# A change to a kernel

A Trainium2 kernel in Tile for eight cores. Each change is traced through the code before it is run; then its result is given, and at the end why.

## The inputs

From the reference program:

~~~python
kernel_name = 'mk_conv_attn_hybrid_d2_conv_nchw256_52d0c3'
~~~

The reference program's inputs, by name, type and shape, before any split over the cores:

~~~text
x: bfloat16 [1, 256, 48, 48]
L0_conv_Wq: bfloat16 [256, 256]
L0_conv_bq: bfloat16 [256]
L0_conv_Wk: bfloat16 [256, 256]
L0_conv_bk: bfloat16 [256]
L0_conv_Wv: bfloat16 [256, 256]
L0_conv_bv: bfloat16 [256]
L0_conv_Wo: bfloat16 [256, 256]
L0_conv_bo: bfloat16 [256]
L1_attn_W0: bfloat16 [256, 256]
L1_attn_b0: bfloat16 [256]
L1_attn_Ws: bfloat16 [256, 64]
L1_attn_bs: bfloat16 [64]
L1_attn_Wqkv: bfloat16 [256, 768]
L1_attn_bqkv: bfloat16 [768]
L1_attn_Wout: bfloat16 [256, 256]
L1_attn_bout: bfloat16 [256]
L1_ffn_Wg: bfloat16 [256, 8]
L1_ffn_bg: bfloat16 [8]
L1_ffn_W1: bfloat16 [8, 256, 1024]
L1_ffn_b1: bfloat16 [8, 1024]
L1_ffn_W2: bfloat16 [8, 1024, 256]
L1_ffn_b2: bfloat16 [8, 256]
~~~

## The kernel

This version passes the check below. Parts that the changes do not touch are left out, as marked.

~~~python
import concourse.bass as bass
import concourse.tile as tile
from concourse import mybir
from concourse.masks import make_identity
ACT = mybir.ActivationFunctionType
ALU = mybir.AluOpType
AX = mybir.AxisListType
F32 = mybir.dt.float32
BF = mybir.dt.bfloat16
I32 = mybir.dt.int32
U32 = mybir.dt.uint32
PSUM = bass.MemoryType.PSUM
GROUPS = [list(range(8))]
NPX = 2304
T = 288
NQ = 1152
TT = 96
QT = 9
NSLOT = 81
SH = 256
XCH = ((0, 448, 288), (448, 704, 448), (1152, 704, 448), (1856, 448, 288))
def input_shard_spec():
    return {}
def kernel(tc, ins, outs):
    nc = tc.nc
    X = ins["x"].rearrange("a c h w -> (a c) (h w)")
    OUT = outs[0].rearrange("a c h w -> (a c) (h w)")
    w = {k: ins[k][:] for k in ins}
    def vec(name):
        return w[name].rearrange("(a n) -> a n", a=1)
    with tc.tile_pool(name="const", bufs=1) as cp, tc.tile_pool(name="work", bufs=1) as wk, tc.tile_pool(name="psT", bufs=1, space=PSUM) as pt:
        def pj(shape, dt=F32):
            return pt.tile(shape, dt, name="pj", tag="pj")
        dum = wk.tile([1, 2], F32, name="dum")
        nc.vector.memset(dum[:], 0.0)
        nc.scalar.activation(dum[:, 1:2], dum[:, 0:1], ACT.Exp)
        rows_e = cp.tile([6, 128], BF, name="rows_e")
        nc.scalar.dma_start(out=rows_e[0:2, :], in_=w["L0_conv_bk"].rearrange("(a n) -> a n", n=128))
        nc.scalar.dma_start(out=rows_e[2:6, :].rearrange("p (d n) -> p d n", d=2), in_=w["L0_conv_bq"].rearrange("(a b n) -> a b n", b=1, n=64).broadcast_to([4, 2, 64]))
        bvb = cp.tile([128, 256], BF, name="bvb")
        nc.scalar.dma_start(out=bvb[:], in_=vec("L0_conv_bv").broadcast_to([128, 256]))
        nhalf = cp.tile([128, 3, 1], F32, name="nhalf")
        nc.vector.memset(nhalf[:], -0.5)
        xs = cp.tile([128, 2, NPX], BF, name="xs")
        for off, n, a in XCH:
            nc.sync.dma_start(out=xs[:, :, off:off + n], in_=X[:, off:off + n].rearrange("(k p) n -> p k n", p=128))
        wz = cp.tile([128, 512], BF, name="wz")
        nc.vector.memset(wz[:], 0.0)
        idb = cp.tile([128, 128], BF, name="idb")
        make_identity(nc, idb[:])
        gm = cp.tile([128, 16, 8], F32, name="gm")
        nc.gpsimd.memset(gm[:], 0.125)
        nc.gpsimd.affine_select(out=gm[:], in_=gm[:], compare_op=ALU.is_ge, fill=0.0, base=0, pattern=[[-8, 16], [0, 8]], channel_multiplier=1)
        nc.gpsimd.affine_select(out=gm[:], in_=gm[:], compare_op=ALU.is_ge, fill=0.0, base=7, pattern=[[8, 16], [0, 8]], channel_multiplier=-1)
        def load2(name, n, eng):
            t = cp.tile([128, 2, n], BF, name="ld_" + name)
            eng.dma_start(out=t[:], in_=w[name].rearrange("(k p) n -> p k n", p=128))
            return t
        wk_n = load2("L0_conv_Wk", 256, nc.gpsimd)
        wq_n = load2("L0_conv_Wq", 256, nc.gpsimd)
        wv_n = load2("L0_conv_Wv", 256, nc.gpsimd)
        n_act = sum(c[2] for c in XCH)
        gmb = cp.tile([128, 128], F32, name="gmb")
        nc.gpsimd.tensor_scalar_mul(gmb[:], gm[:].rearrange("p a b -> p (a b)"), (NPX - n_act) / NPX)
        gmc = cp.tile([128, 128], F32, name="gmc")
        nc.gpsimd.tensor_scalar_mul(gmc[:], gm[:].rearrange("p a b -> p (a b)"), 1.0 / NPX)
        pid = nc.sync.partition_id()
        xc = cp.tile([128, 2, 2 * SH + T], BF, name="xc")
# ... lines 69 to 72 left out
        ones = cp.tile([128, 128], BF, name="ones")
        nc.gpsimd.memset(ones[:], 1.0)
        kvo = cp.tile([128, 2, 516], BF, name="kvo")
        kvs = cp.tile([128, 2, 516], BF, name="kvs")
        kvg = [cp.tile([128, 8, 516], BF, name="kvg%d" % i) for i in range(2)]
        def vview(t, i):
            return t[:, i, 256:516].rearrange("p (h d) -> p h d", h=4)
# ... lines 80 to 88 left out
        rows = cp.tile([66, 128], BF, name="rows")
        nc.sync.dma_start(out=rows[0:64, :], in_=w["L1_ffn_b1"].rearrange("e (a n) -> (e a) n", n=128))
        nc.sync.dma_start(out=rows[64:66, :], in_=w["L1_attn_b0"].rearrange("(a n) -> a n", n=128))
        def loadrow(name, n):
            t = cp.tile([1, n], BF, name="row_" + name)
            nc.sync.dma_start(out=t[:], in_=vec(name))
            return t
# ... lines 96 to 100 left out
        b2n = cp.tile([8, 256], BF, name="b2n")
        nc.sync.dma_start(out=b2n[:], in_=w["L1_ffn_b2"])
        w1 = cp.tile([128, 8, 2, 1024], BF, name="w1")
        w2 = cp.tile([128, 8, 8, 256], BF, name="w2")
        junk = wk.tile([128, 512], BF, name="junk")
        aacc = wk.tile([128, len(XCH), 2], F32, name="aacc")
        nblk = sum((n + 511) // 512 for _, n, _ in XCH)
        b0st = wk.tile([128, nblk, 6], F32, name="b0st")
        b1st = wk.tile([128, len(XCH), 6], F32, name="b1st")
        st = wk.tile([128, 4], F32, name="gst")
        blk = 0
        for c, (off, n, a) in enumerate(XCH):
            nc.scalar.activation(junk[:, 0:a], xs[:, 1, off:off + a], ACT.Copy, accum_out=aacc[:, c, 0:1])
            nc.scalar.activation(junk[:, 0:a], xs[:, 1, off:off + a], ACT.Square, accum_out=aacc[:, c, 1:2])
# ... lines 115 to 119 left out
        for h, b in enumerate((b0st, b1st)):
            nc.vector.bn_aggr(st[:, 2 * h:2 * h + 2], b[:])
            nc.vector.scalar_tensor_tensor(st[:, 2 * h + 1:2 * h + 2], st[:, 2 * h:2 * h + 1], st[:, 2 * h:2 * h + 1], st[:, 2 * h + 1:2 * h + 2], ALU.mult, ALU.add)
        xn = cp.tile([128, 2, 2 * SH + T], BF, name="xn")
        qd = cp.tile([128, QT, 4, 32], BF, name="qd")
        qdf = qd[:].rearrange("p t h n -> p (t h n)")
        wqT = cp.tile([128, 2, 256], BF, name="wqT")
        wkT = cp.tile([128, 2, 256], BF, name="wkT")
        wvT = cp.tile([128, 2, 256], BF, name="wvT")
        woT = cp.tile([128, 2, 256], BF, name="woT")
        w0T = cp.tile([128, 2, 256], BF, name="w0T")
        cole = cp.tile([128, 6], F32, name="cole")
        cols = cp.tile([128, 64], F32, name="cols")
        b0c = cp.tile([128, 2], BF, name="b0c")
        wsf = cp.tile([128, 2, 64], BF, name="wsf")
        bws = cp.tile([1, 64], BF, name="bws")
        bwsb = cp.tile([TT, 64], F32, name="bwsb")
        wq2 = cp.tile([128, 2, 768], BF, name="wq2")
        bq2r = cp.tile([1, 768], BF, name="bq2r")
        woutm = cp.tile([128, 2, 4, 256], BF, name="woutm")
        mask4 = cp.tile([128, 4, 64], BF, name="mask4")
        osb = wk.tile([128, QT, 64], BF, name="osb")
        sel = cp.tile([8, 8, 128], BF, name="sel")
        iot = cp.tile([TT, 8], F32, name="iot")
        idf = cp.tile([128, 128], F32, name="idf")
        with tc.tile_pool(name="psA", bufs=2, space=PSUM) as pa, tc.tile_pool(name="pexp", bufs=9) as pe:
            def big(shape=(128, 2, 512), dt=F32):
                return pa.tile(list(shape), dt, name="s", tag="s")
            def warm(n, ps):
                for _ in range(n):
                    nc.tensor.matmul(ps[:, 0, :], wz[:, 0:128], wz[:], start=True, stop=True)
            def transpose_w(dst, src, eng, ps):
                for co in range(2):
                    for ci in range(2):
                        nc.tensor.transpose(ps[:, ci, co * 128:(co + 1) * 128], src[:, co, ci * 128:(ci + 1) * 128], idb[:])
                eng(dst[:], ps[:])
            op = pa.tile([128, 3, 512], F32, name="o", tag="o", bufs=1)
            warm(13, big())
            nc.tensor.matmul(op[:, 1, 0:6], rows_e[:], idb[:6, :6], start=True, stop=True)
            nc.vector.tensor_copy(cole[:], op[:, 1, 0:6])
            transpose_w(wkT, wk_n, nc.scalar.copy, pj([128, 2, 256], BF))
            transpose_w(wqT, wq_n, nc.scalar.copy, big([128, 2, 256], BF))
            gps = op[:, 0, 0:4]
            for c in range(len(XCH) - 1):
                nc.tensor.matmul(gps[:, 2:4], gmc[:], aacc[:, c, :], start=c == 0, stop=False, skip_group_check=True)
            nc.tensor.matmul(gps[:, 0:2], gm[:].rearrange("p a b -> p (a b)"), st[:, 0:2], start=False, stop=True, skip_group_check=True)
            nc.tensor.matmul(gps[:, 2:4], gmb[:], st[:, 2:4], start=False, stop=False, skip_group_check=True)
            nc.tensor.matmul(gps[:, 2:4], gmc[:], aacc[:, len(XCH) - 1, :], start=False, stop=True, skip_group_check=True)
            gs = wk.tile([128, 2, 2], F32, name="gs")
            nc.vector.tensor_copy(gs[:].rearrange("p a b -> p (a b)"), gps)
            ve = wk.tile([128, 2, 1], F32, name="gve")
            nc.vector.tensor_tensor(ve[:], gs[:, :, 0:1], gs[:, :, 0:1], ALU.mult)
            nc.vector.scalar_tensor_tensor(ve[:], gs[:, :, 1:2], 1e-5, ve[:], ALU.add, ALU.subtract)
            gr = wk.tile([128, 2, 1], F32, name="gr")
            nc.gpsimd.tensor_tensor(gr[:], ve[:], nhalf[:, 0:2, :], ALU.pow)
            transpose_w(wvT, wv_n, nc.scalar.copy, pj([128, 2, 256], BF))
            warm(6, big())
            for h in range(2):
                nc.vector.tensor_scalar(xn[:, h], xc[:, h], gs[:, h, 0:1], gr[:, h, :], ALU.subtract, ALU.mult)
            def proj_k(ps, off, co):
                for k in range(2):
                    nc.tensor.matmul(ps, wkT[:, k, co * 128:(co + 1) * 128], xn[:, k, off:off + SH], start=k == 0, stop=k == 1)
            def evac_k(dst, ps, co, eng):
                out, in_ = dst[:, :, co * 128:(co + 1) * 128], ps.rearrange("p (a n) -> p a n", a=2)
                if eng is nc.scalar:
                    nc.scalar.activation(out, in_, ACT.Identity, bias=cole[:, co:co + 1])
                else:
                    eng.tensor_scalar_add(out, in_, cole[:, co:co + 1])
            def proj_v(dst, ps, off, i):
                for k in range(2):
                    nc.tensor.matmul(ps, xn[:, k, off + i * 128:off + (i + 1) * 128], wvT[:, k, :], start=k == 0, stop=k == 1)
                nc.vector.tensor_tensor(vview(dst, i)[:, :, 0:64], ps.rearrange("p (h d) -> p h d", h=4), bvb[:].rearrange("p (h d) -> p h d", h=4), ALU.add)
# ... lines 192 to 222 left out
            o = pa.tile([128, 3, 512], F32, name="o", tag="o", bufs=1)
            def key_tile(i):
                if i < 2:
                    return kvs[:, i, :]
                return kvg[(i - 2) // 8][:, (i - 2) % 8, :]
            def scores(n):
                s = big()
                runs = []
                for c in range(4):
                    u, j = divmod(4 * n + c, QT)
                    if runs and runs[-1][1] == u:
                        runs[-1][3] += 1
                    else:
                        runs.append([c, u, j, 1])
                for c, u, j, m in runs:
                    i, co = divmod(u, 2)
                    for r in range(2):
                        h = slice(r * 64, r * 64 + 64)
                        nc.tensor.matmul(s[:, r, c * 128:(c + m) * 128], key_tile(i)[h, co * 128:(co + 1) * 128], qdf[h, j * 128:(j + m) * 128], start=True, stop=True)
                return s
            held = []
            def pv(n, p):
                for r in range(2):
                    for c in range(4):
                        u, j = divmod(4 * n + c, QT)
                        i, co = divmod(u, 2)
                        v0 = 256 + (2 * co + r) * 65
                        if j >= 7:
                            held.append((p, r, c, u, j, i, v0))
                            continue
                        for g in range(2):
                            h = slice(g * 64, g * 64 + 64)
                            nc.tensor.matmul(o[:, g, j * 65:j * 65 + 65], p[h, r, c * 128:(c + 1) * 128], key_tile(i)[h, v0:v0 + 65], start=(u == 0 and r == 0 and j == 0), stop=(u == 35 and r == 1), skip_group_check=True)
                if len(held) >= 8 or n == NSLOT - 1:
                    for p, r, c, u, j, i, v0 in held:
                        nc.tensor.matmul(o[:, 2, (j - 7) * 65:(j - 6) * 65], p[:, r, c * 128:(c + 1) * 128], key_tile(i)[:, v0:v0 + 65], start=(u == 0 and r == 0 and j == 7), stop=(u == 35 and r == 1), skip_group_check=True)
                    held.clear()
            work = {}
            def wo_T():
                wop = wk.tile([128, 2, 256], BF, name="wop")
                for co in range(2):
                    nc.gpsimd.tensor_copy(wop[:, co, :].rearrange("p (m a d) -> p m a d", a=2, m=2), wo_n[:, co, :].rearrange("p (a m d) -> p m a d", a=2, m=2))
                ps = pj([128, 2, 256], BF)
                for co in range(2):
                    for m in range(2):
                        nc.tensor.transpose(ps[:, m, co * 128:(co + 1) * 128], wop[:, co, m * 128:(m + 1) * 128], idb[:])
                nc.vector.tensor_copy(woT[:], ps[:])
            def fold_s():
                ps = pj([128, 2, 64])
                for c in range(2):
                    for k in range(2):
                        nc.tensor.matmul(ps[:, c, :], w0T[:, k, c * 128:(c + 1) * 128], ws_n[:, k, :], start=k == 0, stop=k == 1)
                nc.vector.tensor_copy(wsf[:], ps[:])
            def fold_bs():
                ps = pj([1, 64])
                for k in range(2):
                    nc.tensor.matmul(ps[:], b0c[:, k:k + 1], ws_n[:, k, :], start=k == 0, stop=k == 1)
                nc.vector.tensor_tensor(bws[:], ps[:], bs_r[:], ALU.add)
                ps = pj([TT, 64])
                nc.tensor.matmul(ps[:], ones[0:1, 0:TT], bws[:], start=True, stop=True)
                nc.vector.tensor_copy(bwsb[:], ps[:])
            def fold_qkv(c, m):
                ps = pj([128, 384])
                for k in range(2):
                    nc.tensor.matmul(ps[:], w0T[:, k, c * 128:(c + 1) * 128], wqkv_n[:, k, m * 384:(m + 1) * 384], start=k == 0, stop=k == 1)
                nc.vector.tensor_copy(wq2[:, c, m * 384:(m + 1) * 384], ps[:])
            def fold_bq(m):
                ps = pj([1, 384])
                for k in range(2):
                    nc.tensor.matmul(ps[:], b0c[:, k:k + 1], wqkv_n[:, k, m * 384:(m + 1) * 384], start=k == 0, stop=k == 1)
                nc.vector.tensor_tensor(bq2r[:, m * 384:(m + 1) * 384], ps[:], bqkv_r[:, m * 384:(m + 1) * 384], ALU.add)
            def late_cols():
                ps = pj([128, 66], BF)
                nc.tensor.transpose(ps[:], rows[:], idb[:66, :66])
                nc.vector.tensor_copy(cols[:], ps[:, 0:64])
                nc.vector.tensor_copy(b0c[:], ps[:, 64:66])
            def late_const():
# ... lines 300 to 309 left out
                iot_i = cp.tile([TT, 8], I32, name="iot_i")
                nc.gpsimd.iota(iot_i[:], pattern=[[1, 8]], base=0, channel_multiplier=0)
                nc.gpsimd.tensor_copy(iot[:], iot_i[:])
            late = [late_cols, late_const, wo_T, lambda: transpose_w(w0T, w0_n, nc.vector.tensor_copy, pj([128, 2, 256], BF)), fold_s, fold_bs]
# ... lines 314 to 316 left out
            ss = {0: scores(0), 1: scores(1)}
            for n in range(NSLOT):
                p = pe.tile([128, 2, 512], BF, name="p")
                nc.scalar.activation(p[:], ss.pop(n)[:], ACT.Exp, scale=0.125)
                if n + 2 < NSLOT:
                    ss[n + 2] = scores(n + 2)
                pv(n, p)
                for f in work.get(n, ()):
                    f()
            rd = wk.tile([128, QT, 1], F32, name="rd")
            os_ = wk.tile([128, QT, 65], F32, name="os")
# ... lines 328 to 330 left out
            nc.scalar.copy(os_[:, 7:9].rearrange(f), o[:, 2, 0:130])
            nc.vector.reciprocal(rd[:], os_[:, :, 64:65])
            nc.vector.tensor_tensor(osb[:], os_[:, :, 0:64], rd[:].broadcast_to([128, QT, 64]), ALU.mult)
        with tc.tile_pool(name="psU", bufs=1, space=PSUM) as pu, tc.tile_pool(name="psB", bufs=2, space=PSUM) as pb, tc.tile_pool(name="ffn", bufs=4) as fp:
            def pm(shape, dt=F32):
                return pb.tile(shape, dt, name="m", tag="m", bufs=3)
            def copy2(k, dst, src):
                (nc.vector.tensor_copy, nc.scalar.copy)[k](dst, src)
            tt = [pj([TT, 512]), pu.tile([TT, 512], F32, name="pu", tag="pu")]
            def ti(i):
                return tt[i // 2][:, (i % 2) * 256:(i % 2) * 256 + 256]
            for i in range(3):
# ... lines 343 to 345 left out
            oT = wk.tile([128, 2, QT, 32], BF, name="oT")
# ... lines 347 to 355 left out
            def ln_stats(tag):
                st = wk.tile([TT, 3, 6], F32, name=tag + "st")
                mv = wk.tile([TT, 3, 2], F32, name=tag + "mv")
                r = wk.tile([TT, 3, 1], F32, name=tag + "r")
                for i in range(3):
                    nc.vector.bn_stats(st[:, i, :], ti(i))
                    nc.vector.bn_aggr(mv[:, i, :], st[:, i, :])
                nc.gpsimd.tensor_scalar_add(r[:], mv[:, :, 1:2], 1e-5)
                nc.gpsimd.tensor_tensor(r[:], r[:], nhalf[0:TT], ALU.pow)
                return mv, r
            def transpose_tokens(src, name):
                dst = wk.tile([128, 2, T], BF, name=name)
                for k in range(2):
                    ps = pm([128, T], BF)
                    for i in range(3):
                        nc.tensor.transpose(ps[:, i * TT:(i + 1) * TT], src[:, i, k * 128:(k + 1) * 128], idb[:TT, :TT])
                    copy2(k, dst[:, k, :], ps[:])
                return dst
            mv1, r1 = ln_stats("la")
            x1 = wk.tile([TT, 3, 256], BF, name="x1")
            for i in range(3):
                nc.vector.tensor_scalar(x1[:, i, :], ti(i), mv1[:, i, 0:1], None, ALU.subtract)
# ... lines 378 to 384 left out
            sl = wk.tile([TT, 3, 64], F32, name="sl")
            for i in range(3):
                nc.vector.scalar_tensor_tensor(sl[:, i, :], ps[:, i, :], r1[:, i, :], bwsb[:], ALU.mult, ALU.add)
            mx = wk.tile([TT, 3, 1], F32, name="mx")
            nc.vector.tensor_reduce(mx[:], sl[:], AX.X, ALU.max, negate=True)
            se = wk.tile([TT, 3, 64], BF, name="se")
            sm = wk.tile([TT, 3, 1], F32, name="sm")
            for i in range(3):
                nc.scalar.activation(se[:, i, :], sl[:, i, :], ACT.Exp, bias=mx[:, i, :], accum_out=sm[:, i, :])
            smr = wk.tile([TT, 3, 1], F32, name="smr")
            nc.vector.reciprocal(sm[:], sm[:])
            nc.vector.tensor_tensor(smr[:], sm[:], r1[:], ALU.mult)
            swr = wk.tile([TT, 3, 64], BF, name="swr")
            nc.vector.tensor_tensor(swr[:], se[:], smr[:].broadcast_to([TT, 3, 64]), ALU.mult)
            sw = wk.tile([TT, 3, 64], BF, name="sw")
# ... lines 400 to 407 left out
            zs = wk.tile([128, 192], BF, name="zs")
            nc.vector.tensor_copy(zs[:], zp[:].rearrange("p a b -> p (a b)"))
            zall = wk.tile([128, 8, 192], BF, name="zall")
            with tc.collective(replica_groups=GROUPS, shared_outs=[zall[:]], sems=1) as cc:
                (recv,) = cc.sems
                inc = cc.remote_dma_broadcast_einops(zall[:], zs[:], remote_sem=recv, repeat="R p f -> S p R f")
                cc.wait_inc(recv, inc, acquire=[zall[:]])
            swT = wk.tile([64, T], BF, name="swT")
            ps = pm([64, T], BF)
# ... lines 417 to 422 left out
            zb = wk.tile([128, 3, 64], BF, name="zb")
            nc.scalar.copy(zb[:], zsum[:])
            den = wk.tile([128, 64], F32, name="den")
            nc.vector.tensor_scalar_add(den[:], zsum[:, 2, :], 1e-9)
            rden = wk.tile([128, 1, 64], F32, name="rden")
            nc.vector.reciprocal(rden[:, 0, :], den[:])
            mr = wk.tile([128, 4, 64], F32, name="mr")
            nc.vector.tensor_tensor(mr[:], mask4[:], rden[:].broadcast_to([128, 4, 64]), ALU.mult)
            qk = pm([128, 6, 64])
            for n in (2, 3, 0, 1, 4, 5):
                for k in range(2):
                    nc.tensor.matmul(qk[:, n, :], wq2[:, k, n * 128:(n + 1) * 128], zb[:, k, :], start=k == 0, stop=False)
                nc.tensor.matmul(qk[:, n, :], bq2r[:, n * 128:(n + 1) * 128], zb[0:1, 2, :], start=False, stop=True)
            kT2 = wk.tile([128, 2, 64], BF, name="kT2")
            nc.vector.tensor_tensor(kT2[:], qk[:, 2:4, :], rden[:].broadcast_to([128, 2, 64]), ALU.mult)
            qm = wk.tile([128, 2, 4, 64], BF, name="qm")
            for n in range(2):
                nc.vector.tensor_tensor(qm[:, n], qk[:, n:n + 1, :].broadcast_to([128, 4, 64]), mr[:], ALU.mult)
            vT = wk.tile([128, 2, 64], BF, name="vT")
            nc.vector.tensor_tensor(vT[:], qk[:, 4:6, :], rden[:].broadcast_to([128, 2, 64]), ALU.mult)
            sc = pm([128, 4, 64])
# ... lines 444 to 446 left out
            smx = wk.tile([128, 4, 1], F32, name="smx")
            nc.vector.tensor_reduce(smx[:], sc[:], AX.X, ALU.max)
            sd = wk.tile([128, 4, 64], F32, name="sd")
# ... lines 450 to 452 left out
            sz = wk.tile([128, 4, 1], F32, name="sz")
            nc.vector.tensor_reduce(sz[:], sd[:], AX.X, ALU.add)
            nc.vector.reciprocal(sz[:], sz[:])
            sa = wk.tile([128, 4, 64], BF, name="sa")
            nc.vector.tensor_tensor(sa[:], sd[:], sz[:].broadcast_to([128, 4, 64]), ALU.mult)
            vw = wk.tile([128, 2, 2, 256], BF, name="vw")
            for g in range(2):
# ... lines 460 to 463 left out
                nc.scalar.copy(vw[:, g], ps[:])
            aT = wk.tile([128, 2, 128], BF, name="aT")
# ... lines 466 to 473 left out
            ms = wk.tile([64, 256], BF, name="ms")
# ... lines 475 to 477 left out
            mv2, r2 = ln_stats("lf")
            t1 = wk.tile([TT, 3, 256], F32, name="t1")
            for i in range(3):
                nc.scalar.copy(t1[:, i, :], ti(i))
            x2 = wk.tile([TT, 3, 256], BF, name="x2")
            for i in range(3):
                nc.vector.tensor_scalar(x2[:, i, :], ti(i), mv2[:, i, 0:1], r2[:, i, :], ALU.subtract, ALU.mult)
            x2T = transpose_tokens(x2, "x2T")
            accs = [pj([128, 512]), pu.tile([128, 512], F32, name="pu", tag="pu")]
            for c in range(2):
                for i in range(3):
                    nc.tensor.matmul(accs[c][:, i * TT:(i + 1) * TT], t1[:, i, c * 128:(c + 1) * 128], idf[:TT, :TT], start=i == 0, stop=False, skip_group_check=True)
# ... lines 490 to 494 left out
            lgs = wk.tile([TT, 3, 8], F32, name="lgs")
            nc.vector.tensor_copy(lgs[:], lg[:])
            t8 = wk.tile([TT, 3, 8], F32, name="t8")
            i8 = wk.tile([TT, 3, 8], U32, name="i8")
            for i in range(3):
                nc.vector.max_with_indices(t8[:, i, :], i8[:, i, :], lgs[:, i, :])
            i8f = wk.tile([TT, 3, 2], F32, name="i8f")
            nc.vector.tensor_copy(i8f[:], i8[:, :, 0:2])
            dlt = wk.tile([TT, 3, 1], F32, name="dlt")
            nc.vector.tensor_tensor(dlt[:], t8[:, :, 0:1], t8[:, :, 1:2], ALU.subtract)
            gw = wk.tile([TT, 3, 2], F32, name="gw")
# ... lines 506 to 508 left out
            wd0 = wk.tile([TT, 3, 8], F32, name="wd0")
            wd = wk.tile([TT, 3, 8], BF, name="wd")
# ... lines 511 to 517 left out
            wdT = wk.tile([8, T], BF, name="wdT")
            nc.vector.tensor_copy(wdT[:], wdp[:])
            wb = wk.tile([128, 8, T], BF, name="wb")
            for e in range(8):
# ... lines 522 to 526 left out
            def up(m):
                e, t = divmod(m, 8)
                hp = pb.tile([128, T], F32, name="hp", bufs=3)
                for k in range(2):
                    nc.tensor.matmul(hp[:], w1[:, e, k, t * 128:(t + 1) * 128], x2T[:, k, :], start=k == 0, stop=k == 1)
                hs = fp.tile([128, T], BF, name="hs")
                nc.scalar.activation(hs[:], hp[:], ACT.Gelu, bias=cols[:, m:m + 1])
                hw = fp.tile([128, T], BF, name="hw")
                nc.vector.tensor_tensor(hw[:], hs[:], wb[:, e, :], ALU.mult)
                return hw
            def down(m, hw):
                e, t = divmod(m, 8)
                for c in range(2):
                    nc.tensor.matmul(accs[c][:, 0:T], w2[:, e, t, c * 128:(c + 1) * 128], hw[:], start=False, stop=m == 63, skip_group_check=True)
# ... lines 541 to 547 left out
            fo = wk.tile([128, 2, T], BF, name="fo")
            nc.vector.tensor_copy(fo[:, 0, :], accs[0][:, 0:T])
            nc.scalar.copy(fo[:, 1, :], accs[1][:, 0:T])
            fall = wk.tile([128, 8, 2, T], BF, name="fall")
            with tc.collective(replica_groups=GROUPS, shared_outs=[fall[:]], sems=1) as cc:
                (recv,) = cc.sems
                inc = cc.remote_dma_broadcast_einops(fall[:].rearrange("p r c n -> p r (c n)"), fo[:].rearrange("p c n -> p (c n)"), remote_sem=recv, repeat="R p f -> S p R f")
                cc.wait_inc(recv, inc, acquire=[fall[:]])
# ... lines 556 to 558 left out
~~~

## The check

Each version is built for the chip and then run in the instruction-level simulator with its race detector on. The run must end, and the outputs must be finite and agree with the reference within bounds. A version can fail by a data race, a semaphore race, a deadlock, NaN or inf, wrong values, a read of memory that it has not written, or a refusal by the build. The simulator fills memory that was never written with NaN and refuses most reads of bytes that still belong to an earlier tile. Tile gives a tile its slot at its first write; tiles of one tag take their slots in the order in which the code first writes them, while other ready work may be reordered; a deadlock over slots is found when the kernel is built. The race detector takes semaphore waits and drains, with what follows from them, as order. Queue order serves between TensorE's matmuls and transposes, except in the row-tile case below; on another engine it does not order a compute instruction's write after an earlier compute instruction's read, whatever the distance. It also counts as data races, when nothing orders them, two engines on one PSUM bank and 32-partition quadrant, reads included; two matmuls from different row tiles of one tiling mode into one bank and quadrant; and two Pool instructions in which different Q7 cores both read or both write the same 16 partitions, the cores being counted from each operand's start partition. A wait on an engine's compute instruction covers its earlier compute instructions. Most reads of SBUF or PSUM bytes last written under another tensor's name are refused, padding included.

## Change 1, to the kernel above

~~~diff
--- before.py
+++ after.py
@@ -12,6 +12,7 @@
 PSUM = bass.MemoryType.PSUM
 GROUPS = [list(range(8))]
 NPX = 2304
+LIMIT = 2.0 * (8.0 * 60.0) ** 2 / 1.05
 T = 288
 NQ = 1152
 TT = 96
@@ -62,8 +63,6 @@
         n_act = sum(c[2] for c in XCH)
         gmb = cp.tile([128, 128], F32, name="gmb")
         nc.gpsimd.tensor_scalar_mul(gmb[:], gm[:].rearrange("p a b -> p (a b)"), (NPX - n_act) / NPX)
-        gmc = cp.tile([128, 128], F32, name="gmc")
-        nc.gpsimd.tensor_scalar_mul(gmc[:], gm[:].rearrange("p a b -> p (a b)"), 1.0 / NPX)
         pid = nc.sync.partition_id()
         xc = cp.tile([128, 2, 2 * SH + T], BF, name="xc")
         nc.sync.dma_start(out=xc[:, :, 0:SH], in_=X[:, bass.ds(pid * SH + SH, SH)].rearrange("(k p) n -> p k n", p=128))
@@ -103,23 +102,24 @@
         w1 = cp.tile([128, 8, 2, 1024], BF, name="w1")
         w2 = cp.tile([128, 8, 8, 256], BF, name="w2")
         junk = wk.tile([128, 512], BF, name="junk")
-        aacc = wk.tile([128, len(XCH), 2], F32, name="aacc")
+        stc = wk.tile([128, 4], F32, name="stc")
+        aacc = [wk.tile([128, 2], F32, name="aacc%d" % c) for c in range(len(XCH) - 1)] + [stc[:, 2:4]]
         nblk = sum((n + 511) // 512 for _, n, _ in XCH)
         b0st = wk.tile([128, nblk, 6], F32, name="b0st")
         b1st = wk.tile([128, len(XCH), 6], F32, name="b1st")
-        st = wk.tile([128, 4], F32, name="gst")
+        st1 = wk.tile([128, 2], F32, name="st1")
         blk = 0
         for c, (off, n, a) in enumerate(XCH):
-            nc.scalar.activation(junk[:, 0:a], xs[:, 1, off:off + a], ACT.Copy, accum_out=aacc[:, c, 0:1])
-            nc.scalar.activation(junk[:, 0:a], xs[:, 1, off:off + a], ACT.Square, accum_out=aacc[:, c, 1:2])
+            nc.scalar.activation(junk[:, 0:a], xs[:, 1, off:off + a], ACT.Copy, scale=1.0 / NPX, accum_out=aacc[c][:, 0:1])
+            nc.scalar.activation(junk[:, 0:a], xs[:, 1, off:off + a], ACT.Square, scale=1.0 / 48.0, accum_out=aacc[c][:, 1:2])
             m = (n + 511) // 512
             for j in range(m):
                 nc.vector.bn_stats(b0st[:, blk, :], xs[:, 0, off + j * (n // m):off + (j + 1) * (n // m)])
                 blk += 1
             nc.vector.bn_stats(b1st[:, c, :], xs[:, 1, off + a:off + n])
-        for h, b in enumerate((b0st, b1st)):
-            nc.vector.bn_aggr(st[:, 2 * h:2 * h + 2], b[:])
-            nc.vector.scalar_tensor_tensor(st[:, 2 * h + 1:2 * h + 2], st[:, 2 * h:2 * h + 1], st[:, 2 * h:2 * h + 1], st[:, 2 * h + 1:2 * h + 2], ALU.mult, ALU.add)
+        for d, b in ((stc, b0st), (st1, b1st)):
+            nc.vector.bn_aggr(d[:, 0:2], b[:])
+            nc.vector.scalar_tensor_tensor(d[:, 1:2], d[:, 0:1], d[:, 0:1], d[:, 1:2], ALU.mult, ALU.add)
         xn = cp.tile([128, 2, 2 * SH + T], BF, name="xn")
         qd = cp.tile([128, QT, 4, 32], BF, name="qd")
         qdf = qd[:].rearrange("p t h n -> p (t h n)")
@@ -142,29 +142,29 @@
         sel = cp.tile([8, 8, 128], BF, name="sel")
         iot = cp.tile([TT, 8], F32, name="iot")
         idf = cp.tile([128, 128], F32, name="idf")
-        with tc.tile_pool(name="psA", bufs=2, space=PSUM) as pa, tc.tile_pool(name="pexp", bufs=9) as pe:
+        with tc.tile_pool(name="psA", bufs=2, space=PSUM) as pa, tc.tile_pool(name="pexp", bufs=7) as pe:
             def big(shape=(128, 2, 512), dt=F32):
                 return pa.tile(list(shape), dt, name="s", tag="s")
-            def warm(n, ps):
+            def warm(n, ps, rhs):
                 for _ in range(n):
-                    nc.tensor.matmul(ps[:, 0, :], wz[:, 0:128], wz[:], start=True, stop=True)
+                    nc.tensor.matmul(ps[:, 0, 0:rhs.shape[-1]], wz[:, 0:128], rhs, start=True, stop=True)
             def transpose_w(dst, src, eng, ps):
                 for co in range(2):
                     for ci in range(2):
                         nc.tensor.transpose(ps[:, ci, co * 128:(co + 1) * 128], src[:, co, ci * 128:(ci + 1) * 128], idb[:])
                 eng(dst[:], ps[:])
             op = pa.tile([128, 3, 512], F32, name="o", tag="o", bufs=1)
-            warm(13, big())
+            wps = big()
+            warm(13, wps, wz[:])
+            warm(4, wps, xs[:, 0, XCH[2][0]:XCH[2][0] + 512])
             nc.tensor.matmul(op[:, 1, 0:6], rows_e[:], idb[:6, :6], start=True, stop=True)
             nc.vector.tensor_copy(cole[:], op[:, 1, 0:6])
-            transpose_w(wkT, wk_n, nc.scalar.copy, pj([128, 2, 256], BF))
-            transpose_w(wqT, wq_n, nc.scalar.copy, big([128, 2, 256], BF))
             gps = op[:, 0, 0:4]
+            gmf = gm[:].rearrange("p a b -> p (a b)")
             for c in range(len(XCH) - 1):
-                nc.tensor.matmul(gps[:, 2:4], gmc[:], aacc[:, c, :], start=c == 0, stop=False, skip_group_check=True)
-            nc.tensor.matmul(gps[:, 0:2], gm[:].rearrange("p a b -> p (a b)"), st[:, 0:2], start=False, stop=True, skip_group_check=True)
-            nc.tensor.matmul(gps[:, 2:4], gmb[:], st[:, 2:4], start=False, stop=False, skip_group_check=True)
-            nc.tensor.matmul(gps[:, 2:4], gmc[:], aacc[:, len(XCH) - 1, :], start=False, stop=True, skip_group_check=True)
+                nc.tensor.matmul(gps[:, 2:4], gmf, aacc[c][:], start=c == 0, stop=False, skip_group_check=True)
+            nc.tensor.matmul(gps, gmf, stc[:], start=False, stop=False, skip_group_check=True)
+            nc.tensor.matmul(gps[:, 2:4], gmb[:], st1[:], start=False, stop=True, skip_group_check=True)
             gs = wk.tile([128, 2, 2], F32, name="gs")
             nc.vector.tensor_copy(gs[:].rearrange("p a b -> p (a b)"), gps)
             ve = wk.tile([128, 2, 1], F32, name="gve")
@@ -172,8 +172,9 @@
             nc.vector.scalar_tensor_tensor(ve[:], gs[:, :, 1:2], 1e-5, ve[:], ALU.add, ALU.subtract)
             gr = wk.tile([128, 2, 1], F32, name="gr")
             nc.gpsimd.tensor_tensor(gr[:], ve[:], nhalf[:, 0:2, :], ALU.pow)
+            transpose_w(wkT, wk_n, nc.scalar.copy, pj([128, 2, 256], BF))
+            transpose_w(wqT, wq_n, nc.scalar.copy, big([128, 2, 256], BF))
             transpose_w(wvT, wv_n, nc.scalar.copy, pj([128, 2, 256], BF))
-            warm(6, big())
             for h in range(2):
                 nc.vector.tensor_scalar(xn[:, h], xc[:, h], gs[:, h, 0:1], gr[:, h, :], ALU.subtract, ALU.mult)
             def proj_k(ps, off, co):
@@ -225,7 +226,7 @@
                 if i < 2:
                     return kvs[:, i, :]
                 return kvg[(i - 2) // 8][:, (i - 2) % 8, :]
-            def scores(n):
+            def scores(n, shift=None):
                 s = big()
                 runs = []
                 for c in range(4):
@@ -238,7 +239,9 @@
                     i, co = divmod(u, 2)
                     for r in range(2):
                         h = slice(r * 64, r * 64 + 64)
-                        nc.tensor.matmul(s[:, r, c * 128:(c + m) * 128], key_tile(i)[h, co * 128:(co + 1) * 128], qdf[h, j * 128:(j + m) * 128], start=True, stop=True)
+                        nc.tensor.matmul(s[:, r, c * 128:(c + m) * 128], key_tile(i)[h, co * 128:(co + 1) * 128], qdf[h, j * 128:(j + m) * 128], start=True, stop=shift is None)
+                        if shift is not None:
+                            nc.tensor.matmul(s[:, r, c * 128:(c + m) * 128], ones[h, :], shift[h, j * 128:(j + m) * 128], start=False, stop=True)
                 return s
             held = []
             def pv(n, p):
@@ -267,12 +270,46 @@
                     for m in range(2):
                         nc.tensor.transpose(ps[:, m, co * 128:(co + 1) * 128], wop[:, co, m * 128:(m + 1) * 128], idb[:])
                 nc.vector.tensor_copy(woT[:], ps[:])
+            ksq = xs[:].rearrange("p k n -> p (k n)").rearrange("p (i n) -> p i n", n=256)
+            qsq = wk.tile([128, NQ], BF, name="qsq")
+            halves = cp.tile([128, 2], BF, name="halves")
+            flag = wk.tile([1, 1], I32, name="flag")
+            nrm = wk.tile([128, 2], F32, name="nrm")
+            nps = []
+            def squares():
+                nc.gpsimd.memset(halves[:], 0.0)
+                for r in range(2):
+                    nc.gpsimd.memset(halves[r * 64:(r + 1) * 64, r:r + 1], 1.0)
+                nc.gpsimd.tensor_tensor(qsq[:], qdf, qdf, ALU.mult)
+                nc.gpsimd.tensor_tensor(ksq[:, 0:2], kvs[:, :, 0:256], kvs[:, :, 0:256], ALU.mult)
+                for a in range(2):
+                    nc.gpsimd.tensor_tensor(ksq[:, 2 + 8 * a:10 + 8 * a], kvg[a][:, :, 0:256], kvg[a][:, :, 0:256], ALU.mult)
+            def norms(part):
+                if part == 0:
+                    nps.append(pj([128, 128]))
+                    for t in range(QT):
+                        nc.tensor.matmul(nps[0][:, 72 + t:73 + t], qsq[:, t * 128:(t + 1) * 128], ones[:, 0:1], start=True, stop=True)
+                for i in range(6 * part, 6 * part + 6):
+                    for co in range(2):
+                        nc.tensor.matmul(nps[0][:, 4 * i + 2 * co:4 * i + 2 * co + 2], ksq[:, i, co * 128:(co + 1) * 128], halves[:], start=True, stop=True)
+                if part == 2:
+                    nc.vector.tensor_reduce(nrm[:, 0:1], nps[0][:, 0:72], AX.X, ALU.max)
+                    nc.vector.tensor_reduce(nrm[:, 1:2], nps[0][:, 72:81], AX.X, ALU.max)
+            def bound():
+                ps = pj([1, 2, 128])
+                for c in range(2):
+                    nc.tensor.matmul(ps[:, c, :], nrm[:, c:c + 1], idf[:], start=True, stop=True)
+                m2 = wk.tile([1, 2, 1], F32, name="m2")
+                nc.vector.tensor_reduce(m2[:], ps[:], AX.X, ALU.max)
+                pr = wk.tile([1, 1], F32, name="pr")
+                nc.vector.tensor_tensor(pr[:], m2[:, 0, :], m2[:, 1, :], ALU.mult)
+                nc.vector.tensor_single_scalar(flag[:], pr[:], LIMIT, ALU.is_le)
             def fold_s():
                 ps = pj([128, 2, 64])
                 for c in range(2):
                     for k in range(2):
                         nc.tensor.matmul(ps[:, c, :], w0T[:, k, c * 128:(c + 1) * 128], ws_n[:, k, :], start=k == 0, stop=k == 1)
-                nc.vector.tensor_copy(wsf[:], ps[:])
+                nc.vector.tensor_scalar_mul(wsf[:], ps[:], -1.0)
             def fold_bs():
                 ps = pj([1, 64])
                 for k in range(2):
@@ -310,32 +347,74 @@
                 iot_i = cp.tile([TT, 8], I32, name="iot_i")
                 nc.gpsimd.iota(iot_i[:], pattern=[[1, 8]], base=0, channel_multiplier=0)
                 nc.gpsimd.tensor_copy(iot[:], iot_i[:])
+            work[14] = [squares]
+            for t in range(3):
+                work[32 + 2 * t] = [lambda t=t: norms(t)]
+            work[40] = [bound]
             late = [late_cols, late_const, wo_T, lambda: transpose_w(w0T, w0_n, nc.vector.tensor_copy, pj([128, 2, 256], BF)), fold_s, fold_bs]
             late += [lambda c=c, m=m: fold_qkv(c, m) for c in range(2) for m in range(2)] + [lambda: fold_bq(0), lambda: fold_bq(1)]
             for i, f in enumerate(late):
                 work.setdefault(12 + 5 * i, []).append(f)
-            ss = {0: scores(0), 1: scores(1)}
-            for n in range(NSLOT):
-                p = pe.tile([128, 2, 512], BF, name="p")
-                nc.scalar.activation(p[:], ss.pop(n)[:], ACT.Exp, scale=0.125)
-                if n + 2 < NSLOT:
-                    ss[n + 2] = scores(n + 2)
-                pv(n, p)
-                for f in work.get(n, ()):
-                    f()
+            def attend(shift=None):
+                ss = {0: scores(0, shift), 1: scores(1, shift)}
+                for n in range(NSLOT):
+                    p = pe.tile([128, 2, 512], BF, name="p")
+                    nc.scalar.activation(p[:], ss.pop(n)[:], ACT.Exp, scale=0.125)
+                    if n + 2 < NSLOT:
+                        ss[n + 2] = scores(n + 2, shift)
+                    pv(n, p)
+                    if shift is None:
+                        for f in work.get(n, ()):
+                            f()
+            attend()
+            safe = nc.values_load(flag[0:1, 0:1], engines=(mybir.EngineType.PE, mybir.EngineType.Activation, mybir.EngineType.DVE, mybir.EngineType.Pool), min_val=0, max_val=1)
+            with tc.If(safe < 1):
+                mc = wk.tile([128, QT, 10], F32, name="mc")
+                for j in range(QT):
+                    for co in range(2):
+                        cs = slice(co * 128, (co + 1) * 128)
+                        for g, (t, lo, n) in enumerate(((kvs, 0, 2), (kvg[0], 0, 4), (kvg[0], 4, 4), (kvg[1], 0, 4), (kvg[1], 4, 4))):
+                            s = big()
+                            for r in range(2):
+                                h = slice(r * 64, r * 64 + 64)
+                                nc.tensor.matmul(s[:, r, 0:n * 128], qdf[h, j * 128:(j + 1) * 128], t[h, lo:lo + n, cs], start=True, stop=True)
+                            nc.vector.tensor_reduce(mc[:, j, co * 5 + g:co * 5 + g + 1], s[:, :, 0:n * 128], AX.XY, ALU.max)
+                nm = wk.tile([128, 2, 64], BF, name="nm")
+                nc.vector.memset(nm[:], 0.0)
+                for r in range(2):
+                    nc.vector.tensor_reduce(nm[:, r, 0:QT], mc[:], AX.X, ALU.max, negate=True)
+                ps = pj([128, 128], BF)
+                nc.tensor.transpose(ps[:], nm[:].rearrange("p a b -> p (a b)"), idb[:])
+                nmt = wk.tile([128, 1, 128], BF, name="nmt")
+                nc.vector.tensor_copy(nmt[:, 0, :], ps[:])
+                pick = wk.tile([128, QT, 128], BF, name="pick")
+                nc.gpsimd.memset(pick[:], 0.0)
+                for r in range(2):
+                    nc.gpsimd.affine_select(out=pick[:], in_=pick[:], compare_op=ALU.not_equal, fill=1.0, base=-64 * r, pattern=[[-1, QT], [0, 128]], channel_multiplier=1)
+                nc.vector.tensor_tensor(pick[:], pick[:], nmt[:].broadcast_to([128, QT, 128]), ALU.mult)
+                attend(pick[:].rearrange("p t n -> p (t n)"))
             rd = wk.tile([128, QT, 1], F32, name="rd")
-            os_ = wk.tile([128, QT, 65], F32, name="os")
+            os_ = wk.tile([128, 7, 65], F32, name="os")
+            f = "p a b -> p (a b)"
             f = "p a b -> p (a b)"
             nc.scalar.copy(os_[:, 0:7].rearrange(f), o[:, 1, 0:455])
             nc.vector.tensor_tensor(os_[:, 0:7].rearrange(f), o[:, 0, 0:455], os_[:, 0:7].rearrange(f), ALU.add)
-            nc.scalar.copy(os_[:, 7:9].rearrange(f), o[:, 2, 0:130])
-            nc.vector.reciprocal(rd[:], os_[:, :, 64:65])
-            nc.vector.tensor_tensor(osb[:], os_[:, :, 0:64], rd[:].broadcast_to([128, QT, 64]), ALU.mult)
+            o2 = o[:, 2, 0:130].rearrange("p (j d) -> p j d", d=65)
+            nc.vector.reciprocal(rd[:, 7:9], o2[:, :, 64:65])
+            nc.vector.tensor_tensor(osb[:, 7:9], o2[:, :, 0:64], rd[:, 7:9].broadcast_to([128, 2, 64]), ALU.mult)
+            nc.vector.reciprocal(rd[:, 0:7], os_[:, 0:7, 64:65])
+            nc.vector.tensor_tensor(osb[:, 0:7], os_[:, 0:7, 0:64], rd[:, 0:7].broadcast_to([128, 7, 64]), ALU.mult)
         with tc.tile_pool(name="psU", bufs=1, space=PSUM) as pu, tc.tile_pool(name="psB", bufs=2, space=PSUM) as pb, tc.tile_pool(name="ffn", bufs=4) as fp:
             def pm(shape, dt=F32):
                 return pb.tile(shape, dt, name="m", tag="m", bufs=3)
             def copy2(k, dst, src):
                 (nc.vector.tensor_copy, nc.scalar.copy)[k](dst, src)
+            def ph(shape, dt=F32):
+                return pb.tile(shape, dt, name="hp", tag="hp", bufs=3)
+            def warm2(n, rhs):
+                ps = ph([128, rhs.shape[-1]])
+                for _ in range(n):
+                    nc.tensor.matmul(ps[:], rhs[:, 0:128], rhs, start=True, stop=True)
             tt = [pj([TT, 512]), pu.tile([TT, 512], F32, name="pu", tag="pu")]
             def ti(i):
                 return tt[i // 2][:, (i % 2) * 256:(i % 2) * 256 + 256]
@@ -353,15 +432,16 @@
             for i in range(3):
                 for k in range(2):
                     nc.tensor.matmul(ti(i), oT[:, k, 3 * i:3 * i + 3, :].rearrange("p t n -> p (t n)"), woT[:, k, :], start=False, stop=False, skip_group_check=True)
-            def ln_stats(tag):
+            def ln_stats(tag, each=False):
                 st = wk.tile([TT, 3, 6], F32, name=tag + "st")
                 mv = wk.tile([TT, 3, 2], F32, name=tag + "mv")
                 r = wk.tile([TT, 3, 1], F32, name=tag + "r")
                 for i in range(3):
                     nc.vector.bn_stats(st[:, i, :], ti(i))
                     nc.vector.bn_aggr(mv[:, i, :], st[:, i, :])
-                nc.gpsimd.tensor_scalar_add(r[:], mv[:, :, 1:2], 1e-5)
-                nc.gpsimd.tensor_tensor(r[:], r[:], nhalf[0:TT], ALU.pow)
+                for t in (slice(0, 1), slice(1, 2), slice(2, 3)) if each else (slice(0, 3),):
+                    nc.gpsimd.tensor_scalar_add(r[:, t], mv[:, t, 1:2], 1e-5)
+                    nc.gpsimd.tensor_tensor(r[:, t], r[:, t], nhalf[0:TT, t], ALU.pow)
                 return mv, r
             def transpose_tokens(src, name):
                 dst = wk.tile([128, 2, T], BF, name=name)
@@ -374,7 +454,7 @@
             mv1, r1 = ln_stats("la")
             x1 = wk.tile([TT, 3, 256], BF, name="x1")
             for i in range(3):
-                nc.vector.tensor_scalar(x1[:, i, :], ti(i), mv1[:, i, 0:1], None, ALU.subtract)
+                nc.scalar.activation(x1[:, i, :], ti(i), ACT.Identity, bias=mv1[:, i, 0:1], scale=-1.0)
             for i in range(3):
                 nc.tensor.matmul(ti(i), ones[0:1, 0:TT], bout_r[:], start=False, stop=False, skip_group_check=True)
             x1T = transpose_tokens(x1, "x1T")
@@ -382,6 +462,7 @@
             for i in range(3):
                 for k in range(2):
                     nc.tensor.matmul(ps[:, i, :], x1T[:, k, i * TT:(i + 1) * TT], wsf[:, k, :], start=k == 0, stop=k == 1)
+            warm2(9, x1T[:, 0, :])
             sl = wk.tile([TT, 3, 64], F32, name="sl")
             for i in range(3):
                 nc.vector.scalar_tensor_tensor(sl[:, i, :], ps[:, i, :], r1[:, i, :], bwsb[:], ALU.mult, ALU.add)
@@ -393,7 +474,7 @@
                 nc.scalar.activation(se[:, i, :], sl[:, i, :], ACT.Exp, bias=mx[:, i, :], accum_out=sm[:, i, :])
             smr = wk.tile([TT, 3, 1], F32, name="smr")
             nc.vector.reciprocal(sm[:], sm[:])
-            nc.vector.tensor_tensor(smr[:], sm[:], r1[:], ALU.mult)
+            nc.vector.scalar_tensor_tensor(smr[:], sm[:], -1.0, r1[:], ALU.mult, ALU.mult)
             swr = wk.tile([TT, 3, 64], BF, name="swr")
             nc.vector.tensor_tensor(swr[:], se[:], smr[:].broadcast_to([TT, 3, 64]), ALU.mult)
             sw = wk.tile([TT, 3, 64], BF, name="sw")
@@ -407,6 +488,7 @@
                         nc.tensor.matmul(zp[:, c, :], ones[0:TT, :], sw[:, i, :], start=i == 0, stop=i == 2)
             zs = wk.tile([128, 192], BF, name="zs")
             nc.vector.tensor_copy(zs[:], zp[:].rearrange("p a b -> p (a b)"))
+            warm2(9, zs[:])
             zall = wk.tile([128, 8, 192], BF, name="zall")
             with tc.collective(replica_groups=GROUPS, shared_outs=[zall[:]], sems=1) as cc:
                 (recv,) = cc.sems
@@ -428,22 +510,28 @@
             nc.vector.reciprocal(rden[:, 0, :], den[:])
             mr = wk.tile([128, 4, 64], F32, name="mr")
             nc.vector.tensor_tensor(mr[:], mask4[:], rden[:].broadcast_to([128, 4, 64]), ALU.mult)
-            qk = pm([128, 6, 64])
-            for n in (2, 3, 0, 1, 4, 5):
-                for k in range(2):
-                    nc.tensor.matmul(qk[:, n, :], wq2[:, k, n * 128:(n + 1) * 128], zb[:, k, :], start=k == 0, stop=False)
-                nc.tensor.matmul(qk[:, n, :], bq2r[:, n * 128:(n + 1) * 128], zb[0:1, 2, :], start=False, stop=True)
+            def qkv(j):
+                ps = pm([128, 2, 64])
+                for n in range(2):
+                    m = slice((2 * j + n) * 128, (2 * j + n + 1) * 128)
+                    for k in range(2):
+                        nc.tensor.matmul(ps[:, n, :], wq2[:, k, m], zb[:, k, :], start=k == 0, stop=False)
+                    nc.tensor.matmul(ps[:, n, :], bq2r[:, m], zb[0:1, 2, :], start=False, stop=True)
+                return ps
+            ps = qkv(1)
             kT2 = wk.tile([128, 2, 64], BF, name="kT2")
-            nc.vector.tensor_tensor(kT2[:], qk[:, 2:4, :], rden[:].broadcast_to([128, 2, 64]), ALU.mult)
+            nc.vector.tensor_tensor(kT2[:], ps[:], rden[:].broadcast_to([128, 2, 64]), ALU.mult)
+            ps = qkv(0)
             qm = wk.tile([128, 2, 4, 64], BF, name="qm")
             for n in range(2):
-                nc.vector.tensor_tensor(qm[:, n], qk[:, n:n + 1, :].broadcast_to([128, 4, 64]), mr[:], ALU.mult)
-            vT = wk.tile([128, 2, 64], BF, name="vT")
-            nc.vector.tensor_tensor(vT[:], qk[:, 4:6, :], rden[:].broadcast_to([128, 2, 64]), ALU.mult)
-            sc = pm([128, 4, 64])
+                nc.vector.tensor_tensor(qm[:, n], ps[:, n:n + 1, :].broadcast_to([128, 4, 64]), mr[:], ALU.mult)
+            vps = qkv(2)
+            sc = ph([128, 4, 64])
             for b in range(4):
                 for n in range(2):
                     nc.tensor.matmul(sc[n * 64:(n + 1) * 64, b, :], qm[:, n, b, :], kT2[:, n, :], start=True, stop=True)
+            vT = wk.tile([128, 2, 64], BF, name="vT")
+            nc.vector.tensor_tensor(vT[:], vps[:], rden[:].broadcast_to([128, 2, 64]), ALU.mult)
             smx = wk.tile([128, 4, 1], F32, name="smx")
             nc.vector.tensor_reduce(smx[:], sc[:], AX.X, ALU.max)
             sd = wk.tile([128, 4, 64], F32, name="sd")
@@ -461,7 +549,8 @@
                 for n in range(2):
                     for b in range(2):
                         nc.tensor.matmul(ps[b * 64:(b + 1) * 64, n, :], vT[:, n, :], woutm[:, n, 2 * g + b, :], start=True, stop=True)
-                nc.scalar.copy(vw[:, g], ps[:])
+                copy2(g, vw[:, g], ps[:])
+            warm2(6, qm[:, 0].rearrange("p a b -> p (a b)"))
             aT = wk.tile([128, 2, 128], BF, name="aT")
             ps = pm([128, 2, 128], BF)
             for g in range(2):
@@ -475,18 +564,20 @@
             nc.vector.tensor_copy(ms[:], mp[:])
             for i in range(3):
                 nc.tensor.matmul(ti(i), swT[:, i * TT:(i + 1) * TT], ms[:], start=False, stop=i > 0, skip_group_check=True)
-            mv2, r2 = ln_stats("lf")
+            warm2(14, aT[:].rearrange("p a b -> p (a b)"))
+            mv2, r2 = ln_stats("lf", True)
             t1 = wk.tile([TT, 3, 256], F32, name="t1")
             for i in range(3):
                 nc.scalar.copy(t1[:, i, :], ti(i))
             x2 = wk.tile([TT, 3, 256], BF, name="x2")
-            for i in range(3):
-                nc.vector.tensor_scalar(x2[:, i, :], ti(i), mv2[:, i, 0:1], r2[:, i, :], ALU.subtract, ALU.mult)
+            nmr = wk.tile([TT, 1], F32, name="nmr")
+            nc.vector.scalar_tensor_tensor(nmr[:], mv2[:, 1, 0:1], -1.0, r2[:, 1, :], ALU.mult, ALU.mult)
+            for i in range(3):
+                if i == 1:
+                    nc.scalar.activation(x2[:, i, :], ti(i), ACT.Identity, bias=nmr[:], scale=r2[:, i, :])
+                else:
+                    nc.vector.tensor_scalar(x2[:, i, :], ti(i), mv2[:, i, 0:1], r2[:, i, :], ALU.subtract, ALU.mult)
             x2T = transpose_tokens(x2, "x2T")
-            accs = [pj([128, 512]), pu.tile([128, 512], F32, name="pu", tag="pu")]
-            for c in range(2):
-                for i in range(3):
-                    nc.tensor.matmul(accs[c][:, i * TT:(i + 1) * TT], t1[:, i, c * 128:(c + 1) * 128], idf[:TT, :TT], start=i == 0, stop=False, skip_group_check=True)
             lg = pm([TT, 3, 8])
             for i in range(3):
                 for k in range(2):
@@ -517,8 +608,12 @@
                 nc.tensor.transpose(wdp[:, i * TT:(i + 1) * TT], wd[:, i, :], idb[:TT, :TT])
             wdT = wk.tile([8, T], BF, name="wdT")
             nc.vector.tensor_copy(wdT[:], wdp[:])
+            accs = [pj([128, 512]), pu.tile([128, 512], F32, name="pu", tag="pu")]
+            for c in range(2):
+                for i in range(3):
+                    nc.tensor.matmul(accs[c][:, i * TT:(i + 1) * TT], t1[:, i, c * 128:(c + 1) * 128], idf[:TT, :TT], start=i == 0, stop=False, skip_group_check=True)
             wb = wk.tile([128, 8, T], BF, name="wb")
-            for e in range(8):
+            def spread(e):
                 ps = pm([128, T])
                 nc.tensor.matmul(ps[:], sel[:, e, :], wdT[:], start=True, stop=True)
                 nc.vector.tensor_copy(wb[:, e, :], ps[:])
@@ -526,6 +621,8 @@
                 nc.tensor.matmul(accs[c][:, 0:T], b2n[:, c * 128:(c + 1) * 128], wdT[:], start=False, stop=False, skip_group_check=True)
             def up(m):
                 e, t = divmod(m, 8)
+                if t == 0:
+                    spread(e)
                 hp = pb.tile([128, T], F32, name="hp", bufs=3)
                 for k in range(2):
                     nc.tensor.matmul(hp[:], w1[:, e, k, t * 128:(t + 1) * 128], x2T[:, k, :], start=k == 0, stop=k == 1)
@@ -548,10 +645,10 @@
             fo = wk.tile([128, 2, T], BF, name="fo")
             nc.vector.tensor_copy(fo[:, 0, :], accs[0][:, 0:T])
             nc.scalar.copy(fo[:, 1, :], accs[1][:, 0:T])
-            fall = wk.tile([128, 8, 2, T], BF, name="fall")
-            with tc.collective(replica_groups=GROUPS, shared_outs=[fall[:]], sems=1) as cc:
+            fall = xs[:].rearrange("p k n -> p (k n)").rearrange("p (r c n) -> p r c n", r=8, c=2)
+            with tc.collective(replica_groups=GROUPS, shared_outs=[fall], sems=1) as cc:
                 (recv,) = cc.sems
-                inc = cc.remote_dma_broadcast_einops(fall[:].rearrange("p r c n -> p r (c n)"), fo[:].rearrange("p c n -> p (c n)"), remote_sem=recv, repeat="R p f -> S p R f")
-                cc.wait_inc(recv, inc, acquire=[fall[:]])
+                inc = cc.remote_dma_broadcast_einops(fall.rearrange("p r c n -> p r (c n)"), fo[:].rearrange("p c n -> p (c n)"), remote_sem=recv, repeat="R p f -> S p R f")
+                cc.wait_inc(recv, inc, acquire=[fall])
             for c in range(2):
                 (nc.sync, nc.scalar)[c].dma_start(out=OUT[c * 128:(c + 1) * 128, :].rearrange("p (r n) -> p r n", r=8), in_=fall[:, :, c, :])
~~~

### Trace

1. Hunks in order.
 - `LIMIT` is added and `gmc` is removed.
 - `aacc` becomes three tiles plus `stc[:, 2:4]`, and `st` splits into `stc` and `st1`.
 - `pexp` goes from 9 to 7 buffers. `warm` takes an `rhs`, and four warm matmuls read `xs`.
 - The group-statistics matmuls are regrouped and the `wkT`/`wqT` transposes move below them.
 - `scores` gains `shift`. `squares`, `norms` and `bound` are added (tag `pj`, bytes of `xs`, tiles `qsq`, `halves`, `nrm`, `flag`).
 - `wsf` is negated. `work[14]`, `work[32..36]` and `work[40]` are set. The loop becomes `attend`, with a `tc.If` fallback.
 - The `os_` tail is split. `ph`/`warm2` are added on tag `hp`. `x1` is negated on ScalarE and `smr` is negated.
 - `qk` splits into three `pm` tiles, and `sc` moves to `hp`.
 - `ln_stats` gets `each`, and the middle `x2` row goes to ScalarE.
 - `accs` moves later, `spread(e)` moves into `up`, and `fall` becomes a view of `xs`.

2. Statistics: do the new scales agree? Copy with `1.0 / NPX` sums x/2304. Square with `1.0 / 48.0` sums x²/2304, since 48² = 2304. `stc` columns 0:2 hold the mean and E[x²] of half 0; columns 2:4 hold the last chunk's sums. `st1` is weighted by `gmb`. The c = 0 matmul has `start`, which clears the bits of `op` bank 0, so the later `gps` matmul without `start` overwrites columns 0:2 and adds to 2:4. The sums agree with the old ones, and the accumulation matches what the Trainium skill's PSUM page states for `first_mm`. `cole` sits in bank 1.

3. Warm matmuls: `xs[:, 0, 1152:1664]` lies in chunk 2 (1152 to 1856), which was loaded. The output is 512 columns of one bank, never read.

4. Are seven `p` buffers enough with `held`? The columns with j of 7 or 8 are 7, 8, 16, 17, 25, 26 and so on.
 - n=1 holds two entries, n=2 makes four, n=4 makes eight and flushes: p1 to p4.
 - Next, n=6 makes four and n=8 makes eight and flushes. A middle trip: n=10 holds two, n=11 makes four, n=13 makes eight, a span of four tiles.
 - At n=80 the flush is forced.
 A span of four leaves three spare.

5. Tag `pj` has one buffer. `norms(0)` at n=32 takes it for `nps[0]`, used again at 34 and 36. `late[4]` is `fold_s`, at 12+20 = 32, after `norms(0)` in the same list, so its `pj` tile is wanted while `nps[0]` lives. Is that a slot cycle? `norms(1)` and `norms(2)` write a tile that already has its slot and read `ksq` and `halves`, nothing of `fold_s`. They are ready work that may go ahead; after the reduces, `fold_s` gets the slot. `fold_bs` follows at 37 and `bound` at 40. No cycle.

6. `norms` indices: `4 * i + 2 * co + 2` reaches 72 at i=17, co=1, and the query columns run 72 to 80, inside 128. `ksq` is 4608/256 = 18 blocks: 0:2, 2:10, 10:18, all written by Pool before they are read. The query norm counts both duplicated halves, which fits the factor 2 in `LIMIT`, provided the unseen `qd` lines duplicate them. `nrm` by `idf` is fp32 against fp32 with output [1,128]. `idf` is written in unseen lines, presumably in `late_const`.

7. `squares` on Pool. The lines are `nc.gpsimd.memset(halves[:], 0.0)`, then `nc.gpsimd.memset(halves[r * 64:(r + 1) * 64, r:r + 1], 1.0)`, then `nc.gpsimd.tensor_tensor(qsq[:], qdf, qdf, ALU.mult)`. At r=1 the output starts at partition 64. With cores counted from the operand's start partition, core 0 writes 64-79, core 1 80-95, core 2 96-111 and core 3 112-127. The first memset starts at 0, so its core 4 wrote 64-79.
 - Between the two memsets the bytes of column 1 overlap, so a tracked write-after-write edge exists and may carry a wait.
 - The next instruction, `qsq`, starts at 0, so its core 4 writes 64-79, which core 0 of the r=1 memset also writes.
 - Is there a wait between them? `qsq` and `halves` are different tiles, so no tile dependency joins them. The inputs `qdf` do not come from this memset. The `ksq` products likewise touch neither `halves` nor `qsq`.
 - The first reader of `halves` is a TensorE matmul, and no printed Pool instruction near here waits on it.
 The Trainium skill's GPSIMD page says consecutive Pool instructions are no barrier between Q7 cores. Two writes of one 16-partition group by different cores remain unordered. Every other printed Pool operand starts at partition 0, so this is the first printed case; whether `late_const` has one is not visible.

8. Fallback block. `mc` is filled in all 9 × 10 columns. `s[:, r, 0:n * 128]` is at most 512 columns. The row tiles r=0 and r=1 write different banks. `pick` is 1 where p − t − 64r = 0, matching `nm` transposed to partition 64r + j. In `scores` the shift matmul follows its own `start` at once, so the bits are set. `flag` is written before `values_load`.

9. Tail of attention: `o2` is one PSUM input per DVE instruction. ScalarE reads bank 1 while VectorE reads banks 2 and 0. `os_` shrinks to seven rows and the only printed uses stop at 7.

10. Signs: `x1` is mean minus x and `wsf` is negated, so `sl` keeps its sign. `smr` is negative, so `swr` times `x1` keeps its sign. `sw` is made in unseen lines.

11. `psB` uses three `m` and three `hp` banks, plus `pu` and `pj`: eight. `warm2` widths are 288, 192, 256 and 256 fp32, each within 2 KiB. `vps` and two other `pm` tiles fit three slots. `sc` in `hp` is read before its slot rotates.

12. `x2` middle row: bias −mean·r and scale r equal the old formula. `spread(e)` runs at t = 0, before `wb[:, e, :]` is read. `accs` is first written after the last `ti` readers in code order, with `start` at i = 0.

13. `fall` as a view of `xs`: 8 × 2 × 288 = 4608 elements, the same tensor name, and `shared_outs=[fall]` with `acquire=[fall]` covers the earlier `ksq` uses. SBUF falls by 9216 + 4096 bytes against about 5.5 KiB added.

14. Weighing: arithmetic, slots, banks and space close. What stays open is step 7: the r=1 memset of `halves` and the Pool products after it, with different Q7 cores writing partitions 64-127 and no tracked dependency to bring a wait. It does not depend on data and is met in the first pass of `attend`. A wait added by the builder would remove it, but no printed line shows one. The forecast is a data race on Pool, with moderate confidence.

Verdict before the run: it fails with a data race (chance of passing: 43 in 100).

### Result

The version passed the check.

## Why change 1 passed

A near version was refused by the build:

~~~text
ValueError: Not enough space for pool "pexp" with 18 kb per partition, max_allocated=0 in MemoryType.SB. There was 11.125 kb per partition left
Pool allocated at kernel.py:166
~~~

From that version to this one:

~~~diff
--- before.py
+++ after.py
@@ -143,5 +143,5 @@
         iot = cp.tile([TT, 8], F32, name="iot")
         idf = cp.tile([128, 128], F32, name="idf")
-        with tc.tile_pool(name="psA", bufs=2, space=PSUM) as pa, tc.tile_pool(name="pexp", bufs=9) as pe:
+        with tc.tile_pool(name="psA", bufs=2, space=PSUM) as pa, tc.tile_pool(name="pexp", bufs=7) as pe:
             def big(shape=(128, 2, 512), dt=F32):
                 return pa.tile(list(shape), dt, name="s", tag="s")
@@ -271,5 +271,5 @@
                         nc.tensor.transpose(ps[:, m, co * 128:(co + 1) * 128], wop[:, co, m * 128:(m + 1) * 128], idb[:])
                 nc.vector.tensor_copy(woT[:], ps[:])
-            ksq = wk.tile([128, 18, 256], BF, name="ksq")
+            ksq = xs[:].rearrange("p k n -> p (k n)").rearrange("p (i n) -> p i n", n=256)
             qsq = wk.tile([128, NQ], BF, name="qsq")
             halves = cp.tile([128, 2], BF, name="halves")
@@ -388,11 +388,10 @@
                 nmt = wk.tile([128, 1, 128], BF, name="nmt")
                 nc.vector.tensor_copy(nmt[:, 0, :], ps[:])
-                shift = wk.tile([128, QT, 128], BF, name="shift")
                 pick = wk.tile([128, QT, 128], BF, name="pick")
                 nc.gpsimd.memset(pick[:], 0.0)
                 for r in range(2):
                     nc.gpsimd.affine_select(out=pick[:], in_=pick[:], compare_op=ALU.not_equal, fill=1.0, base=-64 * r, pattern=[[-1, QT], [0, 128]], channel_multiplier=1)
-                nc.vector.tensor_tensor(shift[:], pick[:], nmt[:].broadcast_to([128, QT, 128]), ALU.mult)
-                attend(shift[:].rearrange("p t n -> p (t n)"))
+                nc.vector.tensor_tensor(pick[:], pick[:], nmt[:].broadcast_to([128, QT, 128]), ALU.mult)
+                attend(pick[:].rearrange("p t n -> p (t n)"))
             rd = wk.tile([128, QT, 1], F32, name="rd")
             os_ = wk.tile([128, 7, 65], F32, name="os")
@@ -647,9 +646,9 @@
             nc.vector.tensor_copy(fo[:, 0, :], accs[0][:, 0:T])
             nc.scalar.copy(fo[:, 1, :], accs[1][:, 0:T])
-            fall = wk.tile([128, 8, 2, T], BF, name="fall")
-            with tc.collective(replica_groups=GROUPS, shared_outs=[fall[:]], sems=1) as cc:
+            fall = xs[:].rearrange("p k n -> p (k n)").rearrange("p (r c n) -> p r c n", r=8, c=2)
+            with tc.collective(replica_groups=GROUPS, shared_outs=[fall], sems=1) as cc:
                 (recv,) = cc.sems
-                inc = cc.remote_dma_broadcast_einops(fall[:].rearrange("p r c n -> p r (c n)"), fo[:].rearrange("p c n -> p (c n)"), remote_sem=recv, repeat="R p f -> S p R f")
-                cc.wait_inc(recv, inc, acquire=[fall[:]])
+                inc = cc.remote_dma_broadcast_einops(fall.rearrange("p r c n -> p r (c n)"), fo[:].rearrange("p c n -> p (c n)"), remote_sem=recv, repeat="R p f -> S p R f")
+                cc.wait_inc(recv, inc, acquire=[fall])
             for c in range(2):
                 (nc.sync, nc.scalar)[c].dma_start(out=OUT[c * 128:(c + 1) * 128, :].rearrange("p (r n) -> p r n", r=8), in_=fall[:, :, c, :])
~~~

The riskiest point was SBUF space, because the change adds tiles while `pexp` must still fit beside `cp` and `wk`. The rule comes from the message: the pool is refused when its bytes exceed what is left per partition.

A `p` tile is 2 × 512 × 2 = 2048 bytes. In the near version, nine buffers ask for the 18 kb of the message against 11.125 kb left. Its separate tiles `ksq` (18 × 256 × 2 = 9216 bytes), `fall` (8 × 2 × 288 × 2 = 9216) and `shift` (9 × 128 × 2 = 2304) account for 20.25 KiB.

The passing version views both `ksq` and `fall` through `xs`, whose 2 × 2304 × 2 = 9216 bytes match exactly. It multiplies `pick` in place and asks for `bufs=7`, which is 14 KiB. If the message counted every `wk` tile, about 31.4 KiB is left. Which single saving would have sufficed is not run.

Reusing `xs` is sound in order. `ksq` is written after the statistics readers of the same tile. A peer's `fall` data needs this core's `zs`, which comes after `flag` and so after the `ksq` reads. Reads of `fall` wait through `acquire=[fall]`.

The trace in hindsight. Step 7 went wrong. It took `nc.gpsimd.memset(halves[r * 64:(r + 1) * 64, r:r + 1], 1.0)` and the `qsq` product as adjacent on Pool with no order between them, because they share no tile. The core count was right and the hazard is real on trn2, but neither the place in the queue nor indirect waits were checked.

The memsets need no input and may be issued early as ready work. The `qsq` product reads `qdf`, which presumably derives from `xn`, and `xn` needs the Pool result `gr`. A wait on that chain covers earlier Pool instructions. So the likely order is memsets, then `gr`, then `qsq` after a wait. The pass shows only that no race was reported; the schedule is not printed.

Step 13 named the real saving but did not see it as the deciding place. Its remark on `shared_outs=[fall]` with `acquire=[fall]` leaves out the `zs` exchange, which also puts the peers' writes after the `ksq` reads. The counts in steps 4 and 6 hold.

To carry over. When a change adds tiles beside a deep pool, add up the pool's buffers and the new tiles in bytes, and check that each reused view matches its host's size. Before calling two Pool instructions on different cores unordered, ask whether the builder adds a wait between them, and follow the later one's inputs back for a wait on a Pool instruction that is queued at or after the earlier one.
